# A change to a kernel

A Trainium2 kernel in raw Bass. Each change is traced through the code before it is run; then its result is given, and at the end why.

## The inputs

The reference program's inputs, by name, type and shape:

~~~text
x: float32 [2, 1024, 256]
ctx_1024: float32 [2, 77, 256]
fside_1x16xSxS2_0: float32 [1, 16, 1024, 77]
mask_BxS2_bk0: bool [2, 77]
g_xattn: float32 [4]
g_ffn: float32 [4]
L0_xattn_Wq: float32 [256, 256]
L0_xattn_bq: float32 [256]
L0_xattn_Wk: float32 [256, 256]
L0_xattn_bk: float32 [256]
L0_xattn_Wv: float32 [256, 256]
L0_xattn_bv: float32 [256]
L0_xattn_Wp: float32 [256, 256]
L0_xattn_bp: float32 [256]
L0_ffn_W_fc: float32 [1024, 256]
L0_ffn_b_fc: float32 [1024]
L0_ffn_A_fc: float32 [16, 256]
L0_ffn_B_fc: float32 [1024, 16]
L0_ffn_W_proj: float32 [256, 1024]
L0_ffn_b_proj: float32 [256]
L0_ffn_A_proj: float32 [16, 1024]
L0_ffn_B_proj: float32 [256, 16]
L1_xattn_W_a: float32 [256, 256]
L1_xattn_W_p: float32 [100, 256]
L1_xattn_V_p: float32 [1, 100]
L1_ffn_ln_g: float32 [256]
L1_ffn_ln_b: float32 [256]
L1_ffn_w_qkv_l: float32 [256, 1536]
L1_ffn_w_out_l: float32 [512, 256]
L1_ffn_null_q: float32 [256]
L1_ffn_rt_q: float32 [1, 256]
L1_ffn_rt_kv: float32 [1, 256]
L1_ffn_rms_g: float32 [256]
L1_ffn_w_q_h: float32 [256, 512]
L1_ffn_w_kv_h: float32 [256, 8, 128]
L1_ffn_null_kv: float32 [2, 8, 64]
L1_ffn_w_out_h: float32 [512, 256]
L2_xattn_w_sim: float32 [768]
L2_xattn_b_sim: float32 [1]
L2_xattn_W_qv: float32 [1024, 256]
L2_xattn_b_qv: float32 [256]
L2_ffn_wf: float32 [256, 256]
L2_ffn_uf: float32 [256, 256]
L2_ffn_bf: float32 [256]
L2_ffn_wi: float32 [256, 256]
L2_ffn_ui: float32 [256, 256]
L2_ffn_bi: float32 [256]
L2_ffn_wc: float32 [256, 256]
L2_ffn_uc: float32 [256, 256]
L2_ffn_bc: float32 [256]
L2_ffn_wo: float32 [256, 256]
L2_ffn_uo: float32 [256, 256]
L2_ffn_bo: float32 [256]
L2_ffn_in_c: float32 [256]
L3_xattn_q_w: float32 [256, 256]
L3_xattn_q_b: float32 [256]
L3_xattn_k_w: float32 [256, 256]
L3_xattn_k_b: float32 [256]
L3_xattn_v_w: float32 [256, 256]
L3_xattn_v_b: float32 [256]
L3_xattn_o_w: float32 [256, 256]
L3_xattn_o_b: float32 [256]
L3_ffn_gate_w: float32 [16, 256]
L3_ffn_w1: float32 [16, 256, 128]
L3_ffn_w3: float32 [16, 256, 128]
L3_ffn_w2: float32 [16, 128, 256]
~~~

## The kernel

This version passes the check below. Parts that the changes do not touch are left out, as marked.

~~~python
from contextlib import ExitStack
import numpy as np
import concourse.bass as bass
from concourse import mybir
F32 = mybir.dt.float32
BF16 = mybir.dt.bfloat16
U8 = mybir.dt.uint8
ALU = mybir.AluOpType
ACT = mybir.ActivationFunctionType
AX = mybir.AxisListType
P = 128
B, S, D = 2, 1024, 256
NT = B * S // P
HT = S // P
DC = D // P
SC = 77
H16, HD16 = 16, 16
HPC = P // HD16
F0 = 1024
FC = F0 // P
RANK = 16
WIN, PSZ = 4, 100
H8, DH = 8, 64
HDH = H8 * DH
WINDOW = 64
HC = HDH // P
NQ, NKV = 256, 512
FETCH, SEQ_CAP = 9.0 / 8.0, 2048
NE, TOP, INTER = 16, 4, 128
EPS = 1e-5
NEG = -1e30
MAGIC = 12582912.0
PACKS = {
    "const": [("ident", P), ("headmask", HPC), ("ones", P), ("before", P), ("slots", NKV)],
# ... lines 35 to 41 stand in the diff
    "F": [(n, DC * D) for n in ("wf", "wi", "wc", "wo", "uf", "ui", "uc", "uo")] + [("bias", 3 * DC), ("c0", DC)],
    "G": [("wq", DC * D), ("wk", DC * D), ("wv", DC * D), ("wp", DC * D), ("bq", DC), ("bk", DC)],
    "H": [("gate", DC * NE)],
}
ROWS = {"A": [("bv", D), ("bp", D)], "B": [("bproj", D)], "D": [("rtq", D), ("rtkv", D), ("nullq", D), ("nv", HDH)],
        "E": [("bqv", D), ("bsim", 1)], "F": [("bo", D)], "G": [("bv", D), ("bp", D)]}
LOADS = {"A": 32, "B": 48, "C": 16, "D": 64, "E": 32, "F": 32, "G": 32, "H": 80}
def columns(pack):
    at, out = 0, {}
    for name, n in pack:
        out[name] = (at, at + n)
        at += n
    return out, at
class Chain:
    def __init__(self, eng, sem):
        self.eng, self.sem, self.base, self.k, self.i, self.per = eng, sem, 0, 0, None, 0
    def link(self, ins):
        ins.then_inc(self.sem, 1)
        self.k += 1
        if self.i is None:
            self.eng.wait_ge(self.sem, self.base + self.k)
        else:
            self.eng.wait_ge(self.sem, self.i * self.per + (self.base + self.k))
    def follow(self, ins):
        ins.then_inc(self.sem, 1)
        self.k += 1
        self.eng.wait_ge(self.sem, self.base + self.k - 1)
    def settle(self):
        self.eng.wait_ge(self.sem, self.base + self.k)
    def begin(self, i, per):
        self.base += self.k
        self.i, self.per, self.k = i, per, 0
    def end(self, trips):
        assert self.k == self.per, (self.k, self.per)
        self.base, self.i, self.k = self.base + trips * self.per, None, 0
def nth(i, per, k):
    return i * per + (k + 1)
TOTALS = {
    "xn_ready": {"A": 16, "B": 16, "C": 16, "D": 16, "E": 16, "F": 16, "G": 16, "H": 16},
    "xT_ps": {"A": 8, "B": 8, "C": 8, "D": 16, "E": 8, "F": 8, "G": 8, "H": 8},
    "xT_ready": {"A": 8, "B": 8, "C": 8, "D": 16, "E": 8, "F": 8, "G": 8, "H": 8},
    "x_new": {"A": 16, "B": 16, "C": 16, "D": 16, "E": 16, "F": 16, "G": 16, "H": 16},
    "y_ps": {"A": 16, "B": 16, "C": 16, "D": 16, "E": 16, "F": 8, "G": 16, "H": 16},
    "var": {"A": 1, "B": 1, "C": 1, "Dx": 1, "Dh": 1, "E": 1, "F": 1, "G": 1, "H": 1},
# ... lines 86 to 92 stand in the diff
    "o_ps": {"A": 32, "D": 32, "G": 32},
    "on_ready": {"A": 32, "D": 32, "G": 32},
    "oT_ps": {"A": 16, "D": 32, "G": 16},
    "oT_ready": {"A": 16, "D": 32, "G": 16},
    "a_ready": {"C": 2, "E": 8},
    "aT_ps": {"C": 4, "E": 8},
    "aT_ready": {"C": 4, "E": 8},
    "kv_ps": {"A": 1, "G": 1},
    "kv_ready": {"A": 1, "G": 1},
    "sub_ready": {"A": 32, "G": 32},
}
def done(layer, name):
    total = 0
    for each, count in TOTALS[name].items():
        if each == layer:
            return total
        total += count
def build(nc, ins, out):
    ctx = ExitStack()
    with ctx:
        def sb(name, shape, dt=F32):
            return ctx.enter_context(nc.sbuf_tensor(name, shape, dt))
        sems = {}
        def sem(name):
            if name not in sems:
                sems[name] = ctx.enter_context(nc.semaphore(name))
            return sems[name]
# ... lines 120 to 141 left out
        for name in ("G", "H"):
# ... lines 143 to 148 left out
        packs, pk = {}, {}
        for name, pack in PACKS.items():
            cols, n = columns(pack)
            packs[name] = place[name] if name in place else sb(f"pack_{name}", [P, n])
            pk[name] = {k: packs[name][:, a:b] for k, (a, b) in cols.items()}
# ... lines 154 to 158 left out
        ps = ctx.enter_context(nc.psum_tensor("ps", [P, 8, 512], F32))
        ident = pk["const"]["ident"]
        ones = pk["const"]["ones"]
        def carve(specs, base=work, at=0):
            views = {}
            for name, dims in specs:
                n = int(np.prod(dims))
# ... lines 166 to 185 left out
        A = carve([("xn", (B, D)), ("xnT", (DC, B * P)), ("qT", (DC, B * P)), ("sub", (2, HPC * SC)),
                   ("p", (2, HPC * SC)), ("pT", (2, HPC * P)), ("on", (2, P)), ("oT", (B, D)), ("tmp", (B, D)),
                   ("mx", (2, HPC)), ("den", (2, HPC)), ("em", (NU, HPC)), ("rden", (2, HPC))])
# ... lines 189 to 207 left out
        def heads16_pe(pe, L):
            w = pk[L]
# ... lines 210 to 222 left out
            def turn_x(n):
                for b in range(B):
                    pe.wait_ge(s("xn_ready"), nth(n, B, b) + done(L, "xn_ready"))
                    for c in range(DC):
                        mm = nc.tensor.transpose(ps[:, XT_BANK, c * D + b * P:c * D + (b + 1) * P],
                                                 A["xn"][:, b, c * P:(c + 1) * P], ident)
                mm.then_inc(s("xT_ps"), 1)
            def queries(n):
                pe.wait_ge(s("xT_ready"), nth(n, 1, 0) + done(L, "xT_ready"))
                for co in range(DC):
                    for ci in range(DC):
                        mm = nc.tensor.matmul(ps[:, Q_BANK, co * D:(co + 1) * D],
                                              w["wq"][:, ci * D + co * P:ci * D + (co + 1) * P],
                                              A["xnT"][:, ci, :], start=ci == 0, stop=ci == DC - 1)
                mm.then_inc(s("q_ps"), 1)
            def scores(i, u):
# ... lines 239 to 243 left out
                for k in range(2):
# ... lines 245 to 247 left out
                    if L == "G":
# ... lines 249 to 251 left out
                mm.then_inc(s("s_ps"), 1)
            def pair(i, more):
                def turn_p(u):
# ... lines 255 to 257 left out
                    for h in range(HPC):
                        mm = nc.tensor.transpose(ps[0:SC, PT_BANK + h // 4, h % 4 * P:(h % 4 + 1) * P],
                                                 A["p"][:, u % 2, h * SC:(h + 1) * SC], ident)
# ... lines 261 to 271 left out
                def turn_o(b):
# ... lines 273 to 275 left out
                    for c in range(DC):
                        mm = nc.tensor.transpose(OT_REG[:, c * P:(c + 1) * P], A["on"][:, (2 * b + c) % 2, :], ident)
                    mm.then_inc(s("oT_ps"), 1)
                def project(b):
                    pe.wait_ge(s("oT_ready"), nth(i, B, b) + done(L, "oT_ready"))
                    for c in range(DC):
                        mm = nc.tensor.matmul(Y_REG, A["oT"][:, b, c * P:(c + 1) * P], w["wp"][:, c * D:(c + 1) * D],
# ... lines 283 to 311 left out
        def heads16_act(act, L):
            s = lambda n: sem(n if n in TOTALS else f"{L}_{n}")
            def take_x(n):
                act.wait_ge(s("xT_ps"), nth(n, 1, 0) + done(L, "xT_ps"))
                nc.scalar.copy(A["xnT"], ps[:, XT_BANK, :].rearrange("p (c n) -> p c n", c=DC)).then_inc(s("xT_ready"), 1)
# ... lines 317 to 324 left out
            def pair(i, more):
                def take_pT(u):
# ... lines 327 to 329 left out
                    nc.scalar.copy(A["pT"][0:SC, u % 2, :].rearrange("p (k n) -> p k n", k=2),
                                   ps[0:SC, PT_BANK:PT_BANK + 2, :]).then_inc(s("pT_ready"), 1)
                def take_oT(b):
                    act.wait_ge(s("oT_ps"), nth(i, B, b) + done(L, "oT_ps"))
                    nc.scalar.copy(A["oT"][:, b, :], OT_REG).then_inc(s("oT_ready"), 1)
# ... lines 335 to 359 left out
        def heads16_dve(dve, L):
            link = chain_dve.link
            w = pk[L]
# ... lines 363 to 367 left out
            hm = pk["const"]["headmask"]
            for c in range(DC):
                for b in range(B):
                    link(ve.scalar_tensor_tensor(
                        out=KV["kbd"][:, c, b, :].rearrange("p (h s) -> p h s", h=HPC),
                        in0=ps[:, c, b * SC:(b + 1) * SC].rearrange("p (o s) -> p o s", o=1).to_broadcast([P, HPC, SC]),
                        scalar=w["bk"][:, c:c + 1], in1=hm.rearrange("p (h o) -> p h o", o=1).to_broadcast([P, HPC, SC]),
                        op0=ALU.add, op1=ALU.mult))
            if L == "G":
# ... lines 377 to 379 left out
                link(ve.tensor_scalar(maskrow[:, :, :].rearrange("p b s -> p (b s)"), small[0:1, 8:8 + B * SC], NEG, None, ALU.mult))
                link(ve.memset(onesb[:, :], 1.0))
            link(ve.memset(KV["vaug"][0:SC], 1.0))
            for b in range(B):
# ... lines 384 to 386 left out
                if L == "G":
# ... lines 388 to 404 left out
            def shift(i, j, u):
# ... lines 406 to 408 left out
                dve.wait_ge(s("s_ps"), nth(n, NU, u) + done(L, "s_ps"))
# ... lines 410 to 412 left out
                if L == "G":
# ... lines 414 to 424 left out
                ve.tensor_tensor(quad(A["sub"][:, u % 2, :]), src,
                                 m.rearrange("p (k h o) -> p k h o", k=2, o=1).to_broadcast([P, 2, 4, SC]),
                                 ALU.subtract).then_inc(s("sub_ready"), 1)
            def pair(i, j=None, more=True):
                n = i if j is None else i * 2 + j
                def normalise(u):
# ... lines 431 to 442 left out
                    ve.tensor_tensor(A["on"][:, u % 2, :].rearrange("p (h e) -> p h e", h=HPC), o[:, :, 0:HD16],
                                     A["rden"][:, u % 2, :].rearrange("p (h o) -> p h o", o=1).to_broadcast([P, HPC, HD16]),
                                     ALU.mult).then_inc(s("on_ready"), 1)
                def update(b):
                    dve.wait_ge(s("y_ps"), nth(n, B, b) + done(L, "y_ps"))
                    finish(n + b * HT, Y_REG, rw[L]["bp"], {"A": 0, "G": 3}[L], A["tmp"][:, b, :], s("x_new"))
# ... lines 449 to 505 left out
        def ffn_max_dve(dve):
            dve.wait_ge(sem("B_in"), LOADS["B"])
            for k, name in enumerate(("fc", "proj")):
                nc.vector.tensor_reduce(small[:, 300 + k:301 + k], pk["B"][name], AX.X, ALU.max,
                                        apply_absolute_value=True).then_inc(sem("B_absmax"), 1)
        def ffn_setup_pool(pool):
# ... lines 512 to 520 left out
            for k, name in enumerate(("fc", "proj")):
                w, q = pk["B"][name], quant
# ... lines 523 to 535 left out
        def ffn_setup_dve(dve):
            dve.wait_ge(sem("B_quantised"), 2)
            dve.wait_ge(sem("B_lora"), 1)
            for k, name in enumerate(("fc", "proj")):
                w = pk["B"][name]
# ... lines 541 to 543 left out
        def ffn_pe(pe):
            w, lo = pk["B"], pk["lora"]
# ... lines 546 to 556 left out
            def turn_x(n):
                for b in range(B):
                    pe.wait_ge(sem("xn_ready"), nth(n, B, b) + done("B", "xn_ready"))
                    for c in range(DC):
                        mm = nc.tensor.transpose(ps[:, 0, c * D + b * P:c * D + (b + 1) * P],
                                                 BW["xn"][:, b, c * P:(c + 1) * P], ident)
# ... lines 563 to 581 left out
                    mm.then_inc(sem("y_ps"), 1)
# ... lines 583 to 586 left out
        def ffn_act(act):
            def take_x(n):
                act.wait_ge(sem("xT_ps"), nth(n, 1, 0) + done("B", "xT_ps"))
                nc.scalar.copy(BW["xnT"], ps[:, 0, :].rearrange("p (c n) -> p c n", c=DC)).then_inc(sem("xT_ready"), 1)
            def pair(n, more):
                for f in range(FC):
                    act.wait_ge(sem("B_h_ps"), nth(n, FC // 2, f // 2))
                    nc.scalar.activation(BW["hT"][:, f, :], ps[:, 1 + f // 2, f % 2 * D:(f % 2 + 1) * D], ACT.Gelu,
                                         bias=pk["B"]["bfc"][:, f:f + 1]).then_inc(sem("B_h_ready"), 1)
                if more:
                    take_x(n + 1)
            take_x(0)
            with act.Fori(0, HT - 1) as i:
                pair(i, True)
            pair(HT - 1, False)
        def ffn_dve(dve):
            def normed(n):
                for b in range(B):
                    t = n + b * HT
                    nc.vector.tensor_scalar(BW["xn"][:, b, :], x[:, t, :], mean[:, t, :], rstd[:, t, :],
                                            ALU.subtract, ALU.mult).then_inc(sem("xn_ready"), 1)
            def pair(n, more):
                if more:
                    dve.wait_ge(sem("B_h_ps"), nth(n, FC // 2, 0))
                    normed(n + 1)
                for b in range(B):
                    dve.wait_ge(sem("y_ps"), nth(n, B, b) + done("B", "y_ps"))
                    finish(n + b * HT, ps[:, 5 + b, 0:D], rw["B"]["bproj"], 4, BW["tmp"][:, b, :], sem("x_new"))
            normed(0)
            with dve.Fori(0, HT - 1) as i:
                chain_dve.begin(i, 4)
                pair(i, True)
            chain_dve.end(HT - 1)
            pair(HT - 1, False)
        CG, CN = 2, HT // 2
# ... lines 622 to 634 stand in the diff
                for b in range(B):
                    pe.wait_ge(sem("xn_ready"), n * B + b + 1 + done("C", "xn_ready"))
                    for c in range(DC):
                        mm = nc.tensor.transpose(ps[:, n % 2, c * D + b * P:c * D + (b + 1) * P],
                                                 CW["xn"][:, n % 2, b, c * P:(c + 1) * P], ident)
                mm.then_inc(sem("xT_ps"), 1)
            def project_x(n):
                pe.wait_ge(sem("xT_ready"), n + 1 + done("C", "xT_ready"))
                for c in range(DC):
                    mm = nc.tensor.matmul(ps[0:PSZ, 2, 0:B * P], w["wp"][:, c * PSZ:(c + 1) * PSZ], CW["xnT"][:, n % 2, c, :],
# ... lines 645 to 651 stand in the diff
                for b in range(B):
                    for c in range(DC):
                        mm = nc.tensor.matmul(ps[:, 3 + n % 2, b * SC:(b + 1) * SC], CW["xnT"][:, n % 2, c, b * P:(b + 1) * P],
                                              CW["keys"][:, c, b * SC:(b + 1) * SC], start=c == 0, stop=c == DC - 1)
                pe.wait_ge(sem("C_hid_ready"), n + 1)
                for b in range(B):
                    mm = nc.tensor.matmul(ps[:, 3 + n % 2, B * SC + b:B * SC + b + 1], CW["hidT"][0:PSZ, b * P:(b + 1) * P],
                                          w["vp"][0:PSZ, :], start=True, stop=True)
                mm.then_inc(sem("s_ps"), 1)
            def turn_a(g, r):
                for k in range(4):
                    mm = nc.tensor.transpose(ps[0:SC, (6, 2)[r], k * P:(k + 1) * P],
                                             CW["dist"][:, g, (k % B) * CN + 2 * r + k // B, :], ident)
                mm.then_inc(sem("aT_ps"), 1)
            def weigh(g, r):
                pe.wait_ge(sem("aT_ready"), 2 * g + r + 1 + done("C", "aT_ready"))
                if g:
                    pe.wait_ge(sem("x_new"), 4 * (r + 1) + done("C", "x_new"))
                for k in range(4):
                    nc.tensor.matmul(ps[:, ((5, 7), (0, 1))[r][k // B], k % B * D:(k % B + 1) * D],
                                     CW["aT"][0:SC, r, k * P:(k + 1) * P], ctxN[:, k % B, :],
                                     start=True, stop=True).then_inc(sem("y_ps"), 1)
            turn_x(0)
            for n in range(HT):
                if n + 1 < HT:
                    turn_x(n + 1)
                project_x(n)
            for g in range(CG):
                pe.wait_ge(sem("a_ready"), g + 1 + done("C", "a_ready"))
                turn_a(g, 0)
                turn_a(g, 1)
                weigh(g, 0)
# ... lines 684 to 689 stand in the diff
                nc.scalar.copy(CW["xnT"][:, n % 2], ps[:, n % 2, :].rearrange("p (c n) -> p c n", c=DC)).then_inc(sem("xT_ready"), 1)
            def take_hidden(n):
                act.wait_ge(sem("C_hid_ps"), n + 1)
                nc.scalar.activation(CW["hidT"][0:PSZ, :], ps[0:PSZ, 2, 0:B * P], ACT.Tanh).then_inc(sem("C_hid_ready"), 1)
            def take_z(n):
                act.wait_ge(sem("C_score_taken"), n + 1)
                nc.scalar.activation(CW["ez"][:, n // CN, :, n % CN], ps[:, 3 + n % 2, B * SC:B * SC + B], ACT.Exp,
                                     scale=-1.0).then_inc(sem("C_ez_ready"), 1)
            def gauss(g):
                act.wait_ge(sem("C_d2_ready"), g + 1)
                nc.scalar.activation(CW["dist"][:, g], CW["dist"][:, g], ACT.Exp, scale=-0.5).then_inc(sem("C_gauss_ready"), 1)
            def exps(g):
                act.wait_ge(sem("C_sc_ready"), g + 1)
                nc.scalar.activation(CW["e"][:, g], CW["e"][:, g], ACT.Exp).then_inc(sem("C_e_ready"), 1)
            def take_aT(g, r):
                act.wait_ge(sem("aT_ps"), 2 * g + r + 1 + done("C", "aT_ps"))
                if g:
                    act.wait_ge(sem("y_ps"), 4 * (r + 1) + done("C", "y_ps"))
                nc.scalar.copy(CW["aT"][0:SC, r, :], ps[0:SC, (6, 2)[r], :]).then_inc(sem("aT_ready"), 1)
            take_x(0)
            for n in range(HT):
                if n + 1 < HT:
                    take_x(n + 1)
                take_hidden(n)
                take_z(n)
                if n == 4:
                    gauss(0)
                if n == 5:
                    exps(0)
            gauss(1)
            take_aT(0, 0)
            take_aT(0, 1)
            exps(1)
            take_aT(1, 0)
            take_aT(1, 1)
        def local_dve(dve):
# ... lines 726 to 732 stand in the diff
                for b in range(B):
                    t = n + b * HT
# ... lines 735 to 741 stand in the diff
                ez = CW["ez"][:, g].rearrange("p b n -> p (b n)")
                dve.wait_ge(sem("C_ez_ready"), CN * (g + 1))
                link(ve.tensor_scalar(pos[:, 0, :], ez, 1.0, None, ALU.add))
                link(ve.reciprocal(pos[:, 0, :], pos[:, 0, :]))
                link(ve.tensor_scalar(pos[:, 1, :], pos[:, 0, :], float(SC), None, ALU.mult))
                link(ve.tensor_tensor(CW["dist"][:, g], iota, over_s(pos[:, 1, :]), ALU.subtract))
                ve.tensor_tensor(CW["dist"][:, g], CW["dist"][:, g], CW["dist"][:, g], ALU.mult).then_inc(sem("C_d2_ready"), 1)
                link(ve.tensor_scalar(pos[:, 2, :], pos[:, 1, :], MAGIC, None, ALU.add))
                link(ve.tensor_scalar(pos[:, 2, :], pos[:, 2, :], MAGIC, None, ALU.subtract))
                link(ve.tensor_tensor(pos[:, 3, :], pos[:, 2, :], pos[:, 1, :], ALU.is_gt))
                link(ve.tensor_tensor(pos[:, 2, :], pos[:, 2, :], pos[:, 3, :], ALU.subtract))
                link(ve.tensor_tensor(CW["step"], edge, over_s(pos[:, 2, :], SC + 1), ALU.subtract))
                link(ve.tensor_scalar(CW["step"], CW["step"], 0.0, float(WIN), ALU.max, ALU.min))
                link(ve.tensor_tensor(CW["count"], CW["step"][:, :, 1:SC + 1], CW["step"][:, :, 0:SC], ALU.subtract))
            def shifted(g):
                e = CW["e"][:, g]
                link(ve.tensor_scalar(e, CW["count"], 0.0, NEG, ALU.is_equal, ALU.mult))
                link(ve.tensor_tensor(e, e, CW["score"][:, g].rearrange("p b n s -> p (b n) s"), ALU.add))
                link(ve.tensor_reduce(pos[:, 4, :], e, AX.X, ALU.max))
                ve.tensor_tensor(e, e, over_s(pos[:, 4, :]), ALU.subtract).then_inc(sem("C_sc_ready"), 1)
            def weights(g):
                e, a = CW["e"][:, g], CW["dist"][:, g]
                dve.wait_ge(sem("C_e_ready"), g + 1)
                link(ve.tensor_tensor(e, e, CW["count"], ALU.mult))
                link(ve.tensor_reduce(pos[:, 4, :], e, AX.X, ALU.add))
                link(ve.reciprocal(pos[:, 4, :], pos[:, 4, :]))
                dve.wait_ge(sem("C_gauss_ready"), g + 1)
                link(ve.tensor_tensor(a, a, e, ALU.mult))
                ve.tensor_tensor(a, a, over_s(pos[:, 4, :]), ALU.mult).then_inc(sem("a_ready"), 1)
            def update(g, r):
                for k in range(4):
                    t = g * CN + 2 * r + k // B + k % B * HT
                    if k % B == 0:
                        dve.wait_ge(sem("y_ps"), (2 * g + r) * 4 + k + B + done("C", "y_ps"))
# ... lines 776 to 781 stand in the diff
                take_score(n)
                if n + 2 < HT:
                    normed(n + 2)
                if n == 3:
                    counts(0)
                if n == 4:
                    shifted(0)
            counts(1)
            update(0, 0)
            shifted(1)
            update(0, 1)
            weights(1)
            update(1, 0)
            update(1, 1)
        EW = carve([("xn", (B, D)), ("xnT", (DC, B * P)), ("hqT", (DC, B * P)), ("ehT", (DC, B * P)), ("p", (B, SC)),
                    ("aT", (B * P,)), ("RT", (DC, B * SC)), ("simrow", (B * SC,)), ("sim", (NT, SC)), ("mx", (NT, 1)),
                    ("wgt", (NT,)), ("m", (2, B)), ("hc", (DC, B)), ("sum", (2, B, 1)), ("w14", (B, DC, D)), ("tmp", (B, D))])
        def sim_pe(pe):
            w = pk["E"]
            pe.wait_ge(sem("E_in"), LOADS["E"])
            pe.wait_ge(sem("E_setup"), 1)
            for c in range(DC):
                mm = nc.tensor.matmul(ps[0:1, 7, 0:B * SC], w["w2"][:, c:c + 1], ctxT[:, c, :], start=c == 0, stop=c == DC - 1)
            mm.then_inc(sem("E_row_ps"), 1)
            pe.wait_ge(sem("E_row_ready"), 1)
            def turn_x(n):
                for b in range(B):
                    pe.wait_ge(sem("xn_ready"), nth(n, B, b) + done("E", "xn_ready"))
                    for c in range(DC):
                        mm = nc.tensor.transpose(ps[:, 0, c * D + b * P:c * D + (b + 1) * P],
                                                 EW["xn"][:, b, c * P:(c + 1) * P], ident)
                mm.then_inc(sem("xT_ps"), 1)
            def similarity(n):
                pe.wait_ge(sem("xT_ready"), nth(n, 1, 0) + done("E", "xT_ready"))
                for b in range(B):
# ... lines 817 to 819 left out
                    nc.tensor.matmul(ps[:, 1 + b, 0:SC], ones[0:1, :], EW["simrow"][0:1, b * SC:(b + 1) * SC],
                                     start=False, stop=True).then_inc(sem("s_ps"), 1)
# ... lines 822 to 838 left out
            with pe.Fori(0, HT) as i:
                for b in range(B):
                    pe.wait_ge(sem("E_h_back"), nth(i, B, b))
                    for c in range(DC):
                        mm = nc.tensor.transpose(ps[:, 0, c * D + b * P:c * D + (b + 1) * P],
                                                 EW["xn"][:, b, c * P:(c + 1) * P], ident)
                mm.then_inc(sem("E_xT2_ps"), 1)
                pe.wait_ge(sem("a_ready"), nth(i, 1, 0) + done("E", "a_ready"))
                for b in range(B):
                    mm = nc.tensor.transpose(ps[0:SC, 1, b * P:(b + 1) * P], EW["p"][:, b, :], ident)
                mm.then_inc(sem("aT_ps"), 1)
                pe.wait_ge(sem("aT_ready"), nth(i, 1, 0) + done("E", "aT_ready"))
                for c in range(DC):
                    for b in range(B):
                        mm = nc.tensor.matmul(ps[:, 2, c * D + b * P:c * D + (b + 1) * P], ctxN[:, b, c * P:(c + 1) * P],
                                              EW["aT"][0:SC, b * P:(b + 1) * P], start=True, stop=True)
                mm.then_inc(sem("E_hq_ps"), 1)
                pe.wait_ge(sem("E_xT2_ready"), nth(i, 1, 0))
                pe.wait_ge(sem("x_new"), nth(i, B, B - 1) - B + done("E", "x_new"))
# ... lines 858 to 872 left out
                    mm.then_inc(sem("y_ps"), 1)
        def sim_pool(pool):
            with pool.Fori(0, HT) as i:
                for b in range(B):
                    pool.wait_ge(sem("xn_ready"), nth(i, B, b) + done("E", "xn_ready"))
# ... lines 878 to 890 left out
        def sim_act(act):
            with act.Fori(0, HT) as i:
                act.wait_ge(sem("xT_ps"), nth(i, 1, 0) + done("E", "xT_ps"))
                nc.scalar.copy(EW["xnT"], ps[:, 0, :].rearrange("p (c n) -> p c n", c=DC)).then_inc(sem("xT_ready"), 1)
# ... lines 895 to 897 left out
            with act.Fori(0, HT) as i:
# ... lines 899 to 903 left out
                nc.scalar.copy(EW["xnT"], ps[:, 0, :].rearrange("p (c n) -> p c n", c=DC)).then_inc(sem("E_xT2_ready"), 1)
                act.wait_ge(sem("aT_ps"), nth(i, 1, 0) + done("E", "aT_ps"))
                nc.scalar.copy(EW["aT"][0:SC, :], ps[0:SC, 1, 0:B * P]).then_inc(sem("aT_ready"), 1)
                act.wait_ge(sem("E_hq_ps"), nth(i, 1, 0))
                nc.scalar.copy(EW["hqT"], ps[:, 2, :].rearrange("p (c n) -> p c n", c=DC)).then_inc(sem("E_hq_ready"), 1)
        def sim_dve(dve):
            link, ve = chain_dve.link, nc.vector
            w = pk["E"]
            dve.wait_ge(sem("E_in"), LOADS["E"])
# ... lines 913 to 917 left out
            ve.tensor_scalar(EW["simrow"][0:1, :], ps[0:1, 7, 0:B * SC], rw["E"]["bsim"][0:1, :], None,
                             ALU.add).then_inc(sem("E_row_ready"), 1)
            norm_dve(dve, "E")
# ... lines 921 to 925 left out
            def pair(i, more):
                if more:
                    dve.wait_ge(sem("xT_ps"), nth(i, 1, 0) + done("E", "xT_ps"))
                    dve.wait_ge(sem("E_h_kept"), nth(i, B, B - 1))
                    normed(i + 1)
                for b in range(B):
                    t = i + b * HT
                    dve.wait_ge(sem("s_ps"), nth(i, B, b) + done("E", "s_ps"))
# ... lines 934 to 946 left out
            ve.tensor_tensor(wgt, mx, EW["m"][:, 1, :].rearrange("p (b o) -> p b o", o=1).to_broadcast([P, B, HT]),
# ... lines 948 to 952 left out
            link(ve.tensor_tensor(EW["hc"], ps[:, 3, 0:DC * B].rearrange("p (c b) -> p c b", c=DC),
                                  EW["m"][:, 0, :].rearrange("p (o b) -> p o b", o=1).to_broadcast([P, DC, B]), ALU.mult))
# ... lines 955 to 960 left out
            def weights(n):
                for b in range(B):
                    dve.wait_ge(sem("p_ready"), nth(n, B, b) + done("E", "p_ready"))
# ... lines 964 to 967 left out
            def update(i, more):
# ... lines 969 to 972 left out
                for b in range(B):
                    dve.wait_ge(sem("y_ps"), nth(i, B, b) + done("E", "y_ps"))
                    finish(i + b * HT, ps[:, 5 + b, 0:D], rw["E"]["bqv"], 2, EW["tmp"][:, b, :], sem("x_new"))
# ... lines 976 to 984 left out
        def rnn_pe(pe):
            w = pk["F"]
            pe.wait_ge(sem("F_in"), LOADS["F"])
            pe.wait_ge(sem("x_new"), NT + done("E", "x_new"))
            for g in range(3):
                for co in range(DC):
                    for ci in range(DC):
                        mm = nc.tensor.matmul(ps[:, 7, g * DC + co:g * DC + co + 1],
                                              w["u" + "fic"[g]][:, ci * D + co * P:ci * D + (co + 1) * P],
                                              w["c0"][:, ci:ci + 1], start=ci == 0, stop=ci == DC - 1)
            mm.then_inc(sem("F_u0_ps"), 1)
            def turn_x(n):
                for b in range(B):
                    pe.wait_ge(sem("xn_ready"), nth(n, B, b) + done("F", "xn_ready"))
                    for c in range(DC):
                        mm = nc.tensor.transpose(ps[:, 0, c * D + b * P:c * D + (b + 1) * P],
                                                 GW["xn"][:, b, c * P:(c + 1) * P], ident)
                mm.then_inc(sem("xT_ps"), 1)
            def gate_part(b, g, kind, v):
                for co in range(DC):
                    for ci in range(DC):
                        mm = nc.tensor.matmul(ps[:, 1 + 3 * b + g, co * P:(co + 1) * P],
                                              w[kind + "fic"[g]][:, ci * D + co * P:ci * D + (co + 1) * P], v[:, ci, :],
                                              start=kind == "w" and co == 0 and ci == 0,
# ... lines 1009 to 1030 left out
                mm.then_inc(sem("y_ps"), 1)
# ... lines 1032 to 1035 left out
        def rnn_act(act):
            def take_x(n):
                act.wait_ge(sem("xT_ps"), nth(n, 1, 0) + done("F", "xT_ps"))
                nc.scalar.copy(GW["xnT"], ps[:, 0, :].rearrange("p (c n) -> p c n", c=DC)).then_inc(sem("xT_ready"), 1)
            def pair(i, more):
                for b in range(B):
                    for g in range(3):
                        act.wait_ge(sem("F_z_ps"), nth(i, B * 3, b * 3 + g))
                        for co in range(DC):
                            a = nc.scalar.activation(GW[GATES[g]][:, co, :], ps[:, 1 + 3 * b + g, co * P:(co + 1) * P],
                                                     ACT.Tanh, bias=GW["bias"][:, b, g * DC + co:g * DC + co + 1],
# ... lines 1047 to 1049 left out
                    act.wait_ge(sem("y_ps"), nth(i, 1, 0) + done("F", "y_ps"))
# ... lines 1051 to 1057 left out
        def rnn_dve(dve):
            link, ve = chain_dve.link, nc.vector
            w = pk["F"]
# ... lines 1061 to 1073 left out
            def pair(i, more):
# ... lines 1075 to 1093 left out
                dve.wait_ge(sem("y_ps"), nth(i, 1, 0) + done("F", "y_ps"))
                ve.tensor_tensor(GW["y"], ps[:, 7, :].rearrange("p (b d) -> p b d", b=B),
                                 rw["F"]["bo"].rearrange("p (o d) -> p o d", o=1).to_broadcast([P, B, D]),
# ... lines 1097 to 1108 left out
        RT = carve([("s", (NG, HT)), ("u", (NG, HT)), ("y", (NG, HT + 1)), ("e", (NG, HT + 1)), ("sc", (NG, HT)), ("n", (NG, HT)),
                    ("tie", (NG, HT)), ("sure", (NG, HT)), ("sel", (NG, HT)), ("pos", (NG, HT)), ("one", (NG, HT)),
# ... lines 1111 to 1113 left out
        pos_cols = RT["pos"].rearrange("p g (t o) -> p (g t) o", o=1)
        flat32 = lambda v: v.rearrange("p g t -> p (g t)")
        def over_t(v):
            return v.rearrange("p (g o) -> p g o", o=1).to_broadcast([P, NG, HT])
# ... lines 1118 to 1127 left out
        def light_dve(dve):
            link, ve = chain_dve.link, nc.vector
            w, r = pk["D"], rw["D"]
# ... lines 1131 to 1154 left out
            with dve.Fori(0, B) as b:
# ... lines 1156 to 1172 left out
                def row_max(n, u):
                    dve.wait_ge(sem("s_ps"), nth(n, 2, u) + done("D", "s_ps"))
# ... lines 1175 to 1180 left out
                def normalise(n, u):
# ... lines 1182 to 1184 left out
                    ve.tensor_tensor(LW["on"][:, u, :].rearrange("p (h e) -> p h e", h=4),
                                     ps[:, 7, 0:D].rearrange("p (h e) -> p h e", h=4),
                                     LW["rs"][:, u, :].rearrange("p (h o) -> p h o", o=1).to_broadcast([P, 4, DH]),
                                     ALU.mult).then_inc(sem("on_ready"), 1)
                def update(n):
                    dve.wait_ge(sem("y_ps"), nth(n, 1, 0) + done("D", "y_ps"))
# ... lines 1191 to 1207 left out
        def light_act(act):
            w = pk["D"]
            with act.Fori(0, B) as b:
# ... lines 1211 to 1221 left out
                for m in range(HC * 3):
                    act.wait_ge(sem("D_k_ps"), nth(b, HC * 3, m))
                    nc.scalar.copy(LB["kT"][:, m // 3, m % 3 * (SPAN // 3):(m % 3 + 1) * (SPAN // 3)],
# ... lines 1225 to 1239 left out
                def take_oT(n, u):
                    act.wait_ge(sem("oT_ps"), nth(n, 2, u) + done("D", "oT_ps"))
                    nc.scalar.copy(LW["oT"][:, u, :], ps[:, 7, 0:D]).then_inc(sem("oT_ready"), 1)
# ... lines 1243 to 1257 left out
        def light_pe(pe):
            w = pk["D"]
            pe.wait_ge(sem("D_in"), LOADS["D"])
            pe.wait_ge(sem("D_zeros"), 1)
            with pe.Fori(0, B) as b:
                with pe.Fori(0, HT // 2) as i2:
                    for j in range(2):
                        n = b * HT + i2 * 2 + j
                        pe.wait_ge(sem("xn_ready"), n + 1 + done("D", "xn_ready"))
                        for c in range(DC):
                            mm = nc.tensor.transpose(ps[:, j, c * P:(c + 1) * P], LW["xn"][:, j, c * P:(c + 1) * P], ident)
# ... lines 1269 to 1295 left out
                def scores(n, i, u):
# ... lines 1297 to 1308 left out
                    mm.then_inc(sem("s_ps"), 1)
                def turn_p(n, u):
# ... lines 1311 to 1313 left out
                    for h in range(4):
                        for k in range(2):
                            m = 2 * h + k
                            mm = nc.tensor.transpose(ps[:, 5 + m // 4, m % 4 * P:(m % 4 + 1) * P],
                                                     LW["p"][:, u, h, k * P:(k + 1) * P], ident)
# ... lines 1319 to 1330 left out
                def turn_o(n, u):
                    pe.wait_ge(sem("on_ready"), nth(n, 2, u) + done("D", "on_ready"))
                    for c in range(2):
                        mm = nc.tensor.transpose(ps[:, 7, c * P:(c + 1) * P], LW["on"][:, u, c * P:(c + 1) * P], ident)
# ... lines 1335 to 1342 left out
                    mm.then_inc(sem("y_ps"), 1)
# ... lines 1344 to 1367 left out
        def route_dve(dve):
            link, ve = chain_dve.link, nc.vector
            s, u, y, e = RT["s"], RT["u"], RT["y"], RT["e"]
            for r, k in enumerate((NQ, NKV)):
                logk = float(np.log(np.float32(min(k * FETCH, SEQ_CAP))))
                link(ve.memset(RT["k"][:, r * B:(r + 1) * B], float(k)))
                link(ve.memset(RT["a"][:, r * B:(r + 1) * B], float(np.log(np.float32(S)) - np.float32(logk))))
# ... lines 1375 to 1377 left out
            with dve.Fori(0, SPELLS) as i:
# ... lines 1379 to 1384 left out
                for k in range(SPELL):
                    if k == 0:
                        link(ve.tensor_tensor(u, e[:, :, 0:HT], over_t(e[:, :, HT]), ALU.min))
                    else:
                        for r in range(2):
                            g = slice(r * B, (r + 1) * B)
                            link(ve.scalar_tensor_tensor(
                                out=u[:, g], in0=ps[:, 0, g].rearrange("p (g o) -> p g o", o=1).to_broadcast([P, B, HT]),
# ... lines 1393 to 1429 left out
            link(ve.scalar_tensor_tensor(out=flat32(RT["pos"]), in0=ps[:, 2, 0:NG * HT], scalar=1.0, in1=flat32(RT["sel"]),
                                         op0=ALU.add, op1=ALU.mult))
            link(ve.tensor_scalar(RT["pos"], RT["pos"], -1.0, None, ALU.add))
# ... lines 1433 to 1457 left out
        def route_pe(pe):
# ... lines 1459 to 1463 left out
            nc.tensor.transpose(ps[0:NG * HT, 0, 0:P], flat32(RT["sc"]), ident).then_inc(sem("D_scT_ps"), 1)
            def prefix(v, bank):
                out_ = ps[:, bank, 0:NG * HT].rearrange("p (g t) -> p g t", g=NG)
                nc.tensor.matmul(out_, pk["const"]["before"], v, start=True, stop=False, skip_group_check=True)
# ... lines 1468 to 1482 left out
        def heavy_dve(dve):
            link, ve = chain_dve.link, nc.vector
            w, r = pk["D"], rw["D"]
            link(ve.tensor_copy(RT["rmsg"], w["rmsg"]))
            slots = pk["const"]["slots"]
            with dve.Fori(0, B) as b:
# ... lines 1489 to 1509 left out
                for qc in range(QC):
# ... lines 1511 to 1535 left out
                    wide = lambda v: v.rearrange("p (h o) -> p h o", o=1).to_broadcast([P, H8, DH])
# ... lines 1537 to 1553 left out
        def heavy_act(act):
            with act.Fori(0, B) as b:
# ... lines 1556 to 1566 left out
                for m in range(4):
                    act.wait_ge(sem("D_selT_ps"), nth(b, 4, m))
                    nc.scalar.copy(HWK["selT"][:, m // 2, m % 2 * 512:(m % 2 + 1) * 512], ps[:, 4 + m, :]
                                   ).then_inc(sem("D_selT"), 1)
                for qc in range(QC):
# ... lines 1572 to 1581 left out
                    nc.scalar.copy(HWK["oT"], ps[:, 5, :].rearrange("p (c n) -> p c n", c=HC)).then_inc(sem("D_ohT"), 1)
        def heavy_pe(pe):
            w = pk["D"]
            with pe.Fori(0, B) as b:
# ... lines 1586 to 1598 left out
                for m in range(QC + KC):
# ... lines 1600 to 1602 left out
                    for c in range(DC):
                        mm = nc.tensor.transpose(ps[:, 6 + m % 2, c * P:(c + 1) * P], HWK["xg"][:, m % 2, c * P:(c + 1) * P], ident)
# ... lines 1605 to 1622 left out
                for m in range(4):
                    pe.wait_ge(sem("D_qh"), nth(b, HC, m))
                    for t in range(4):
                        mm = nc.tensor.transpose(ps[:, 4 + m, t * P:(t + 1) * P],
                                                 HB["selq"][:, m % 2 * 4 + t, m // 2 * P:(m // 2 + 1) * P], ident)
# ... lines 1628 to 1630 left out
                for qc in range(QC):
# ... lines 1632 to 1642 left out
                    def turn_p(h):
# ... lines 1644 to 1646 left out
                        for k in range(KC):
                            mm = nc.tensor.transpose(ps[:, 2 + h % 2, k * P:(k + 1) * P], HWK["p"][:, h % 2, k * P:(k + 1) * P], ident)
# ... lines 1649 to 1665 left out
                    for c in range(HC):
                        mm = nc.tensor.transpose(ps[:, 5, c * P:(c + 1) * P], HWK["o"][:, c * P:(c + 1) * P], ident)
# ... lines 1668 to 1692 left out
        def moe_pe(pe):
            w = pk["H"]
            pe.wait_ge(sem("H_in"), LOADS["H"])
            with pe.Fori(0, HT) as i:
                for b in range(B):
                    pe.wait_ge(sem("xn_ready"), nth(i, B, b) + done("H", "xn_ready"))
                    for c in range(DC):
                        mm = nc.tensor.transpose(ps[:, 0, c * D + b * P:c * D + (b + 1) * P],
                                                 MW["xn"][:, b, c * P:(c + 1) * P], ident)
# ... lines 1702 to 1714 left out
            with pe.Fori(0, NBLK) as i:
# ... lines 1716 to 1737 left out
                for t in range(4):
                    for c in range(DC):
                        mm = nc.tensor.transpose(ps[:, t, c * P:(c + 1) * P], MW["accT"][:, c, t * P:(t + 1) * P], ident)
                    mm.then_inc(sem("y_ps"), 1)
                pe.wait_ge(sem("x_new"), nth(i, 4, 3) + done("H", "x_new"))
        def moe_act(act):
            with act.Fori(0, HT) as i:
                act.wait_ge(sem("xT_ps"), nth(i, 1, 0) + done("H", "xT_ps"))
                nc.scalar.copy(xnT_all[:, :, :, bass.ds(i * P, P)],
                               ps[:, 0, :].rearrange("p (c b n) -> p c b n", c=DC, b=B)).then_inc(sem("H_xT_all"), 1)
                nc.scalar.copy(MW["xnT"], ps[:, 0, :].rearrange("p (c n) -> p c n", c=DC)).then_inc(sem("xT_ready"), 1)
            act.wait_ge(sem("H_lsub"), 1)
            nc.scalar.activation(MW["pr"], MW["pr"], ACT.Exp).then_inc(sem("H_exp"), 1)
            with act.Fori(0, NBLK) as i:
# ... lines 1752 to 1755 left out
                for c in range(DC):
                    nc.scalar.copy(MW["accT"][:, c, :], ps[:, 6 + c, :]).then_inc(sem("H_accT"), 1)
        def moe_dve(dve):
# ... lines 1759 to 1770 left out
            per_t = lambda v: v.rearrange("p (t o) -> p t o", o=1).to_broadcast([P, NT, NE])
# ... lines 1772 to 1795 left out
            link(ve.tensor_copy(identb, ident))
# ... lines 1797 to 1816 left out
                    dve.wait_ge(sem("y_ps"), nth(i, 4, t) + done("H", "y_ps"))
# ... lines 1818 to 1829 left out
        def _(sp):
# ... lines 1831 to 1843 left out
            for name in ("A", "B", "lora", "C", "D", "E", "F"):
# ... lines 1845 to 1849 left out
            load("G")
# ... lines 1851 to 1862 left out
        def _(act):
# ... lines 1864 to 1869 left out
            norm_act(act, "C")
# ... lines 1871 to 1876 left out
            norm_act(act, "E")
# ... lines 1878 to 1880 left out
            norm_act(act, "G")
            heads16_act(act, "G")
# ... lines 1883 to 1885 left out
        def _(pe):
# ... lines 1887 to 1895 left out
            heads16_pe(pe, "G")
            moe_pe(pe)
        @block.vector
        def _(dve):
            nonlocal chain_dve
            chain_dve = Chain(dve, sem("dve_chain"))
# ... lines 1902 to 1914 left out
            norm_dve(dve, "C")
            local_dve(dve)
            dve.wait_ge(sem("x_new"), NT + done("C", "x_new"))
# ... lines 1918 to 1924 left out
            dve.wait_ge(sem("x_new"), NT + done("E", "x_new"))
            rnn_dve(dve)
            dve.wait_ge(sem("x_new"), NT + done("F", "x_new"))
            norm_dve(dve, "G")
            heads16_dve(dve, "G")
            dve.wait_ge(sem("x_new"), NT + done("G", "x_new"))
            norm_dve(dve, "H")
            moe_dve(dve)
def chunked(w):
    k = w.shape[0] // P
    return w.reshape(k, P, -1).transpose(1, 0, 2).reshape(P, -1)
def kernel(**inputs):
    import ml_dtypes
    import concourse.bacc as bacc
    from concourse.bass_utils import run_bass_kernel_spmd
    v = {k: np.asarray(a) for k, a in inputs.items()}
    a, f = "L0_xattn_", "L0_ffn_"
    packs = {
        "const": [np.eye(P, dtype=np.float32), np.kron(np.eye(HPC), np.ones((HD16, 1))).astype(np.float32),
                  np.ones((P, P), np.float32), np.triu(np.ones((P, P), np.float32), 1),
                  np.broadcast_to(np.arange(NKV, dtype=np.float32), (P, NKV))],
        "pack_A": [chunked(v[a + "Wq"].T), chunked(v[a + "Wk"].T), chunked(v[a + "Wv"].T), chunked(v[a + "Wp"].T),
                   chunked(v[a + "bq"][:, None]), chunked(v[a + "bk"][:, None])],
        "pack_B": [chunked(v[f + "W_fc"].T), chunked(v[f + "W_proj"].T), chunked(v[f + "b_fc"][:, None])],
        "pack_lora": [v[f + "A_fc"], v[f + "B_fc"].T, v[f + "A_proj"], v[f + "B_proj"].T],
        "pack_G": [chunked(v["L3_xattn_" + n + "_w"].T) for n in "qkvo"]
                  + [chunked(v["L3_xattn_" + n + "_b"][:, None]) for n in "qk"],
    }
    wkv = v["L1_ffn_w_kv_h"]
    null_k = np.zeros((HDH, H8), np.float32)
# ... lines 1955 to 1964 stand in the diff
                   chunked(v["L1_ffn_rms_g"][:, None]), chunked(null_k)],
        "pack_E": [chunked(v["L2_xattn_W_qv"])] + [chunked(w[:, None]) for w in np.split(v["L2_xattn_w_sim"], 3)],
        "pack_F": [chunked(v["L2_ffn_" + n].T) for n in ("wf", "wi", "wc", "wo", "uf", "ui", "uc", "uo")]
                  + [chunked(v["L2_ffn_" + n][:, None]) for n in ("bf", "bi", "bc", "in_c")],
        "pack_H": [chunked(v["L3_ffn_gate_w"].T)],
    }
    rows = {
        "rows_D": [v["L1_ffn_rt_q"][0], v["L1_ffn_rt_kv"][0], v["L1_ffn_null_q"], v["L1_ffn_null_kv"][1].reshape(-1)],
        "rows_E": [v["L2_xattn_b_qv"], v["L2_xattn_b_sim"]],
        "rows_F": [v["L2_ffn_bo"]],
        "rows_A": [v[a + "bv"], v[a + "bp"]],
        "rows_B": [v[f + "b_proj"]],
        "rows_G": [v["L3_xattn_v_b"], v["L3_xattn_o_b"]],
    }
    arrays = {k: np.concatenate(p, axis=1) for k, p in packs.items()}
    arrays |= {k: np.concatenate(p) for k, p in rows.items()}
    ctx = v["ctx_1024"]
    masked = np.zeros((B, HT, 2 * P), bool)
    masked[0, :, 3 * WINDOW:] = masked[1, :, :WINDOW] = masked[:, 0, :WINDOW] = masked[:, -1, 3 * WINDOW:] = True
    experts = lambda w: w.reshape(NE, DC, P, INTER).transpose(2, 0, 1, 3)
    arrays |= {
        "x": v["x"], "gates": np.concatenate([v["g_xattn"], v["g_ffn"]]), "ctx": ctx,
        "ctxT": ctx.transpose(2, 0, 1).reshape(DC, P, B * SC).transpose(1, 0, 2),
        "mask": v["mask_BxS2_bk0"], "maskT": v["mask_BxS2_bk0"].T,
        "fside": v["fside_1x16xSxS2_0"],
        "maskR": np.where(masked, NEG, 0.0).astype(ml_dtypes.bfloat16),
        "maskL": np.kron(np.eye(B), np.ones((1, WINDOW))).astype(ml_dtypes.bfloat16),
        "esel": np.tile(np.kron(np.eye(NE), np.ones((1, P))), (3, 1)).astype(ml_dtypes.bfloat16).reshape(3 * NE, NE, P),
# ... lines 1993 to 1995 left out
    arrays = {f"in_{k}": np.ascontiguousarray(a) for k, a in arrays.items()}
    ins = {k[3:]: nc.dram_tensor(k, a.shape, mybir.dt.from_np(a.dtype), kind="ExternalInput").ap()
# ... lines 1998 to 2001 left out
~~~

## The check

Each version is built for the chip and then run in the instruction-level simulator with its race detector on. The run must end, and the outputs must be finite and agree with the reference within bounds. A version can fail by a data race, a semaphore race, a deadlock, NaN or inf, wrong values, a read of memory that it has not written, or a refusal by the build. The simulator fills memory that was never written with NaN and refuses most reads of bytes that still belong to an earlier tile.

## Change 1, to the kernel above

~~~diff
--- before.py
+++ after.py
@@ -35,7 +35,7 @@
     "A": [("wq", DC * D), ("wk", DC * D), ("wv", DC * D), ("wp", DC * D), ("bq", DC), ("bk", DC)],
     "B": [("fc", DC * F0), ("proj", FC * D), ("bfc", FC)],
     "lora": [("afc", D), ("bfcT", F0), ("aproj", F0), ("bprojT", D)],
-    "C": [("wp", DC * PSZ), ("wa", DC * D), ("vp", 1), ("iota", SC), ("edge", SC + 1)],
+    "C": [("wp", DC * PSZ), ("wa", DC * D), ("vp", 1), ("iota", SC), ("woff", WIN)],
     "D": [("wqkv", DC * 3 * HDH), ("wout", HC * D), ("wqh", DC * HDH), ("wkh", DC * HDH), ("wvh", DC * HDH),
           ("wouth", HC * D), ("lng", DC), ("lnb", DC), ("rmsg", DC), ("nk", HC * H8)],
     "E": [("wqv", 4 * DC * D), ("w1", DC), ("w2", DC), ("w3", DC)],
@@ -86,7 +86,7 @@
     "std": {"A": 1, "B": 1, "C": 1, "Dx": 1, "Dh": 1, "E": 1, "F": 1, "G": 1, "H": 1},
     "q_ps": {"A": 8, "D": 16, "G": 8},
     "q_ready": {"A": 8, "D": 16, "G": 8},
-    "s_ps": {"A": 32, "C": 9, "D": 32, "E": 16, "G": 32},
+    "s_ps": {"A": 32, "C": 10, "D": 32, "E": 16, "G": 32},
     "p_ready": {"A": 32, "D": 32, "E": 16, "G": 32},
     "pT_ps": {"A": 32, "D": 32, "G": 32},
     "pT_ready": {"A": 32, "D": 32, "G": 32},
@@ -622,13 +622,20 @@
         CT = B * CN
         CW = carve([("xn", (2, B, D)), ("xnT", (2, DC, B * P)), ("hidT", (B * P,)), ("keys", (DC, B * SC)), ("score", (CG, B, CN, SC)),
                     ("step", (CT, SC + 1)), ("count", (CT, SC)), ("e", (CG, CT, SC)), ("dist", (CG, CT, SC)), ("aT", (2, 4 * P)),
-                    ("ez", (CG, B, CN)), ("pos", (5, CT))])
+                    ("ez", (CG, B, CN)), ("pos", (5, CT)), ("edge", (SC + 1,))])
+        CW["waT"] = CW["aT"].rearrange("p a b -> p (a b)")[:, 0:DC * D].rearrange("p (c n) -> p c n", c=DC)
         def local_pe(pe):
             w = pk["C"]
             pe.wait_ge(sem("C_in"), LOADS["C"])
             for co in range(DC):
                 for qi in range(DC):
-                    mm = nc.tensor.matmul(ps[:, 7, co * B * SC:(co + 1) * B * SC], w["wa"][:, qi * D + co * P:qi * D + (co + 1) * P],
+                    mm = nc.tensor.transpose(ps[:, 7, qi * D + co * P:qi * D + (co + 1) * P],
+                                             w["wa"][:, co * D + qi * P:co * D + (qi + 1) * P], ident)
+            mm.then_inc(sem("s_ps"), 1)
+            pe.wait_ge(sem("C_keys_ready"), 1)
+            for co in range(DC):
+                for qi in range(DC):
+                    mm = nc.tensor.matmul(ps[:, 7, co * B * SC:(co + 1) * B * SC], CW["waT"][:, qi, co * P:(co + 1) * P],
                                           ctxT[:, qi, :], start=qi == 0, stop=qi == DC - 1)
             mm.then_inc(sem("s_ps"), 1)
             def turn_x(n):
@@ -645,7 +652,7 @@
                                           start=c == 0, stop=c == DC - 1)
                 mm.then_inc(sem("C_hid_ps"), 1)
                 if n == 0:
-                    pe.wait_ge(sem("C_keys_ready"), 1)
+                    pe.wait_ge(sem("C_keys_ready"), 2)
                 if n >= 2:
                     pe.wait_ge(sem("C_score_taken"), n - 1)
                     pe.wait_ge(sem("C_ez_ready"), n - 1)
@@ -684,6 +691,8 @@
                 weigh(g, 1)
         def local_act(act):
             act.wait_ge(sem("s_ps"), 1 + done("C", "s_ps"))
+            nc.scalar.copy(CW["waT"], ps[:, 7, :].rearrange("p (c n) -> p c n", c=DC)).then_inc(sem("C_keys_ready"), 1)
+            act.wait_ge(sem("s_ps"), 2 + done("C", "s_ps"))
             nc.scalar.copy(CW["keys"], ps[:, 7, 0:DC * B * SC].rearrange("p (c n) -> p c n", c=DC)).then_inc(sem("C_keys_ready"), 1)
             def take_x(n):
                 act.wait_ge(sem("xT_ps"), n + 1 + done("C", "xT_ps"))
@@ -726,7 +735,7 @@
             link, ve = chain_dve.link, nc.vector
             pos = CW["pos"]
             iota = pk["C"]["iota"].rearrange("p (o s) -> p o s", o=1).to_broadcast([P, CT, SC])
-            edge = pk["C"]["edge"].rearrange("p (o s) -> p o s", o=1).to_broadcast([P, CT, SC + 1])
+            edge = CW["edge"].rearrange("p (o s) -> p o s", o=1).to_broadcast([P, CT, SC + 1])
             over_s = lambda v, n=SC: v.rearrange("p (t o) -> p t o", o=1).to_broadcast([P, CT, n])
             dve.wait_ge(sem("C_in"), LOADS["C"])
             def normed(n):
@@ -735,7 +744,7 @@
                     ve.tensor_scalar(CW["xn"][:, n % 2, b, :], x[:, t, :], mean[:, t, :], rstd[:, t, :],
                                      ALU.subtract, ALU.mult).then_inc(sem("xn_ready"), 1)
             def take_score(n):
-                dve.wait_ge(sem("s_ps"), n + 2 + done("C", "s_ps"))
+                dve.wait_ge(sem("s_ps"), n + 3 + done("C", "s_ps"))
                 ve.tensor_copy(CW["score"][:, n // CN, :, n % CN, :],
                                ps[:, 3 + n % 2, 0:B * SC].rearrange("p (b s) -> p b s", b=B)).then_inc(sem("C_score_taken"), 1)
             def counts(g):
@@ -776,6 +785,9 @@
                     finish(t, ps[:, ((5, 7), (0, 1))[r][k // B], k % B * D:(k % B + 1) * D], None, 1, None, sem("x_new"))
             normed(0)
             normed(1)
+            link(ve.memset(CW["edge"][:, 0:1], NEG))
+            link(ve.tensor_scalar(CW["edge"][:, 1:SC], pk["C"]["iota"][:, 0:SC - 1], 3.0, None, ALU.add))
+            link(ve.memset(CW["edge"][:, SC:SC + 1], -NEG))
             for n in range(HT):
                 if n == 6:
                     weights(0)
@@ -1955,10 +1967,10 @@
     for h in range(H8):
         null_k[h * DH:(h + 1) * DH, h] = v["L1_ffn_null_kv"][0, h]
     packs |= {
-        "pack_C": [chunked(v["L1_xattn_W_p"].T), chunked(v["L1_xattn_W_a"].T),
+        "pack_C": [chunked(v["L1_xattn_W_p"].T), chunked(v["L1_xattn_W_a"]),
                    np.concatenate([v["L1_xattn_V_p"][0], np.zeros(P - PSZ, np.float32)])[:, None],
                    np.broadcast_to(np.arange(SC, dtype=np.float32), (P, SC)),
-                   np.broadcast_to(np.concatenate([[-1e9], np.arange(SC - 1) + 3.0, [1e9]]).astype(np.float32), (P, SC + 1))],
+                   np.broadcast_to(np.arange(WIN, dtype=np.float32) - 2, (P, WIN))],
         "pack_D": [chunked(v["L1_ffn_w_qkv_l"]), chunked(v["L1_ffn_w_out_l"]), chunked(v["L1_ffn_w_q_h"]),
                    chunked(wkv[:, :, :DH].reshape(D, HDH)), chunked(wkv[:, :, DH:].reshape(D, HDH)),
                    chunked(v["L1_ffn_w_out_h"]), chunked(v["L1_ffn_ln_g"][:, None]), chunked(v["L1_ffn_ln_b"][:, None]),
~~~

### Trace

1. The hunks, in order.
 - PACKS["C"]: `edge` (78 columns) gives way to `woff` (4 columns).
 - TOTALS: `s_ps` for C goes from 9 to 10.
 - CW carve: a new `edge` of 78 columns, and a view `waT` over the first 512 columns of `aT`.
 - local_pe: four transposes of `wa` into bank 7, an `s_ps` increment, a wait on `C_keys_ready` 1, then the key matmuls with `waT` as stationary operand. The wait at `n == 0` goes to 2.
 - local_act: a copy of bank 7 to `waT`, then a wait on `s_ps` 2 before the keys copy.
 - local_dve: `edge` is read from CW, `take_score` waits n + 3, and three linked writes build `edge`.
 - Host: W_a is packed untransposed, and `woff` replaces the edge row.

2. Host pack against PACKS. Widths are wp 2*100, wa 512, vp 1, iota 77, woff 4, which is 794. The host list gives 200, 512, 1, 77 and `np.arange(WIN) - 2` with 4 columns, in the same order. The dtype stays float32. No printed line reads `woff`, and the only printed reader of the old pack edge was the replaced line. The pack agrees.

3. Does the transpose give the stationary operand the old code had? Old: `wa[p, qi*D + co*P + m]` from W_a.T is W_a[co*P+m, qi*P+p]. New pack: `wa[p, co*D + qi*P + m]` = W_a[co*P+p, qi*P+m]. The transposed block at `qi*D + co*P` has row r, column c equal to W_a[co*P+c, qi*P+r]. `CW["waT"][:, qi, co*P:(co+1)*P]` reads columns qi*256 + co*128, the same place. For co=1, qi=0: source columns 256..383, PSUM columns 128..255, read back as `waT[:, 0, 128:256]`. The contraction still runs over qi with `ctxT[:, qi, :]`. Values are preserved.

4. Bank 7 at transpose time. Columns written are 0..127, 256..383, 128..255 and 384..511, so 512 float32 in all, exactly 2 KiB. Can one transpose spoil another? The Trainium skill's PSUM page says a first flag clears status bits over the bank but not data, and that four transposes may share a bank. The ACT read of `ps[:, 7, :]` therefore sees all four. The increment is on the last transpose, and the skill's TensorE page has matmuls completing in program order, so one increment covers four.

5. Hand-off of bank 7 for the second use. PE waits `C_keys_ready` 1, incremented by the ACT copy that read the bank. Only then do the key matmuls write columns 0..307. The co=0 group ends before co=1 starts, so clearing bits at co=1 harms no open group. ACT waits `s_ps` at 2 + done and copies 308 columns. `C_keys_ready` 2 is awaited by PE at `n == 0`, before `scores` reads `keys`, and well before `weigh` writes bank 7 again. The `turn_x(0)` and `turn_x(1)` calls issued ahead of that wait use banks 0 and 1. No collision remains in this chain.

6. Could the new ping-pong lock? PE: `s_ps` 1, needs `C_keys_ready` 1. ACT: needs `s_ps` 1, gives 1, needs `s_ps` 2. PE gives 2, ACT gives 2. There is no cycle here. ACT reaches local_act only after `norm_act(act, "C")`, whose lines are left out; the printed code shows no need for PE's layer-C work in it.

7. Semaphore counts. PE increments `s_ps` for C twice and then once per n for HT = 8, total 10, as TOTALS says. `take_score(0)` waits done + 3, which is the first score; n=4 waits 7 and n=7 waits 10. Layers D, E and G take their base from `done`, which moves by one. If `take_score` had stayed at n + 2 it would pass early, but the hunk moved it. Only ACT increments `C_keys_ready`, in order, and the second increment depends on PE having passed the first wait.

8. `waT` over `aT`. Work columns: xn 1024, xnT 1024, hidT 256, keys 308, score 1232, step 624, count 616, e 1232, dist 1232 put `aT` at 7548..8571. `waT` is 7548..8059, which is `aT[:, 0, :]`. Does `take_aT(0, 0)` overwrite it while PE still reads? ACT has already waited `s_ps` 2, set by the last key matmul, before any take_aT. `weigh` reads rows 0:SC after `aT_ready`, so it sees the new data. Shapes match: the rearranged view is [P, 2, 256], as is the PSUM view.

9. `waT` is now written at the start of the layer, where `aT` used to be written late. Could earlier-layer users of those work bytes still be active? ACT issues the copy after `norm_act(act, "C")`; its waits and the BW layout are left out. ACT's keys copy already wrote the same work area at this point, though at other columns, so that proves nothing about 7548 onward. The norm needs layer B's finished x, which would put B's DVE work behind it, but the line is unseen and no printed line contradicts the order. A small residue stays.

10. `edge` contents. Memset index 0 to -1e30, indices 1..76 get iota 0..75 plus 3, which is 3..78, and index 77 gets 1e30. The old row was -1e9, 3..78, 1e9. In counts, `edge` minus a position is clamped to 0..4, so the ends give 0 and 4 as before, all finite. All 78 columns are written before `counts(0)` at n == 3.

11. DVE order for `edge`. The iota read follows `dve.wait_ge(sem("C_in"), LOADS["C"])`. Each of the three writes is a `link`, which increments the chain and waits, so the read-after-write need on VectorE is met. The chain is outside a `Fori` there, so the base + k form applies; a later `begin` folds k into base. The neighbours `normed(0)` and `normed(1)` write only `xn`, disjoint from columns 8628..8705.

12. Space: 78 columns more in work, 74 fewer in the pack. The work size is left out; the growth is 312 bytes.

13. Forecast. No fault follows from the printed lines. The riskiest new access is the reuse of `aT` and bank 7 for the transposed weight, closed by `pe.wait_ge(sem("C_keys_ready"), 1)` and `act.wait_ge(sem("s_ps"), 2 + done("C", "s_ps"))`. The remaining doubt is the early write into work in step 9. A pass is expected.

Verdict before the run: it passes the check (chance of passing: 89 in 100).

### Result

The version passed the check. It also gave the right result on a Trainium2 chip.

## Why change 1 passed

A near version failed with a data race:

~~~text
PsumBankConflict: PSUM bank conflict (core 0): DVE READ(ps) and the earlier PE WRITE(ps) both use PSUM bank 5, partitions 0-31, and nothing orders them: the earlier instruction is PE instruction #1015 and engine DVE is only synchronized with PE instructions through #1004.
Prior Instruction I-1583 :  PE Matmult out=[dt.float32@ps_set+2688:[[4096, 128], [1, 128]]] in=[dt.float32@pack_const_set:[[904, 128], [1, 128]], dt.float32@pack_C_set+456:[[794, 128], [1, 128]]] start_tensor_calc=True stop_tensor_calc=True is_transpose=True tile_size=(128, 128) tile_position=(0, 0) 
[cut]
~~~

From that version to this one:

~~~diff
--- before.py
+++ after.py
@@ -630,5 +630,5 @@
             for co in range(DC):
                 for qi in range(DC):
-                    mm = nc.tensor.transpose(ps[:, 5, qi * D + co * P:qi * D + (co + 1) * P],
+                    mm = nc.tensor.transpose(ps[:, 7, qi * D + co * P:qi * D + (co + 1) * P],
                                              w["wa"][:, co * D + qi * P:co * D + (qi + 1) * P], ident)
             mm.then_inc(sem("s_ps"), 1)
@@ -692,5 +692,5 @@
         def local_act(act):
             act.wait_ge(sem("s_ps"), 1 + done("C", "s_ps"))
-            nc.scalar.copy(CW["waT"], ps[:, 5, :].rearrange("p (c n) -> p c n", c=DC)).then_inc(sem("C_keys_ready"), 1)
+            nc.scalar.copy(CW["waT"], ps[:, 7, :].rearrange("p (c n) -> p c n", c=DC)).then_inc(sem("C_keys_ready"), 1)
             act.wait_ge(sem("s_ps"), 2 + done("C", "s_ps"))
             nc.scalar.copy(CW["keys"], ps[:, 7, 0:DC * B * SC].rearrange("p (c n) -> p c n", c=DC)).then_inc(sem("C_keys_ready"), 1)
~~~

The place most easily broken is PE's entry into layer C. `local_pe` starts with `pe.wait_ge(sem("C_in"), LOADS["C"])`, which concerns loads only, so PE can reach its transposes while DVE still finishes layer B. DVE's last `finish(n + b * HT, ps[:, 5 + b, 0:D], ...)` calls read banks 5 and 6; layer B's other printed accesses use bank 0 and banks 1 to 4. The transposes target `ps[:, 7, ...]`, and the `waT` copy reads the same bank. Bank 7 in layer B's setup is not printed.

The near version wrote the transposes to `ps[:, 5, ...]`. Its message names PE #1015 at offset 2688, which is 5*512 + 128: bank 5, `co` = 1, `qi` = 0. The source offset 456 is 200 + 256, the same block. DVE was synchronized with PE only through #1004, so the write could meet a DVE read. The message cuts off the reader; it is likely the b = 0 `finish` of layer B, since `update` in layer C waits on later `y_ps` increments.

The rule is on the Trainium skill's PSUM page and in the message: two engines on one bank and quadrant need an order, whatever the columns. Within layer C, `pe.wait_ge(sem("C_keys_ready"), 1)` orders the `waT` copy before the key matmuls reuse bank 7.

The trace in hindsight. The forecast was right. Steps 3, 5, 7 and 8 decided it: transposed blocks, bank 7 hand-off, the tenth `s_ps` and the `waT` columns recount correctly. Step 5 misnames one function: layer C's PE code prints no `scores`, and the matmuls that read `keys` stand in `project_x`, after the wait at `n == 0`. The gap is in steps 4 to 6: they treat bank 7 only inside layer C and never ask which DVE reads of layer B are still open when PE arrives, the risk the near version met. Step 9 asks that for the work bytes, on left-out lines, but not for PSUM. The pass settles its doubt for this simulator run, which reports no race; the chip run gave the right result. Step 6 also leans on left-out `norm_act` lines.

To carry over. When a change adds PE writes at the start of a phase whose only wait is for loads, check the chosen PSUM bank against the previous phase's last VectorE and ScalarE accesses, not just its uses inside the new phase.
